# A change to a kernel

A Trainium2 kernel in Tile for eight cores. Each change is traced through the code before it is run; then its result is given, and at the end why.

## The inputs

From the reference program:

~~~python
kernel_name = 'mk_recurrent_d1_jaxref_r8_22ec8c'
~~~

The reference program's inputs, by name, type and shape, before any split over the cores:

~~~text
L0_attn_x: bfloat16 [4, 1024, 128]
L0_attn_Wqkv: bfloat16 [384, 128]
L0_attn_Wout: bfloat16 [128, 128]
L0_ffn_wqkv: bfloat16 [2, 128, 1536]
L0_ffn_q_scale: bfloat16 [2, 64]
L0_ffn_k_scale: bfloat16 [2, 64]
L0_ffn_wo: bfloat16 [2, 512, 128]
L0_ffn_ln_g: bfloat16 [2, 128]
L0_ffn_ln_b: bfloat16 [2, 128]
L0_ffn_w1: bfloat16 [2, 128, 682]
L0_ffn_b1: bfloat16 [2, 682]
L0_ffn_w2: bfloat16 [2, 341, 128]
L0_ffn_b2: bfloat16 [2, 128]
~~~

## The kernel

This version passes the check below.

~~~python
import contextlib
import numpy as np
import ml_dtypes
import concourse.bass as bass
from concourse import mybir
AF = mybir.ActivationFunctionType
ALU = mybir.AluOpType
BF = mybir.dt.bfloat16
H = mybir.dt.float16
F32 = mybir.dt.float32
I32 = mybir.dt.int32
TK = 640
HID = 341
B_START = 384
KC = ((0, 384), (384, 640))
QC = ((64, 384), (384, 640))
WINS = ((0, 1, 2, 3, 4), (5, 6, 7, 8))
TILES = ((0, 1, 2), (3, 4))
CH = (128, 128, 85)
def input_shard_spec():
    return {"L0_attn_x": (("core_a", "core_b"), None, None)}
def _tables():
    t = np.arange(TK, dtype=np.float64)
    half = np.arange(0, 64, 2, dtype=np.float64)
    ang = (1.0 / 10000.0 ** (half / 64.0))[:, None] * t[None, :]
    base = (half + 0.4 * 64) / (1.4 * 64)
    s = base[:, None] ** ((t - TK // 2) / 32.0)[None, :]
    rep = lambda m: np.tile(m, (4, 1))
    rot = np.stack([rep(np.cos(ang)), rep(np.sin(ang))], 1).astype(np.float16)
    stab = np.stack([rep(s), rep(1.0 / s)], 1).astype(np.float32)
    inv8 = 1.0 / 10000.0 ** (np.arange(0, 8, 2, dtype=np.float64) / 8.0)
    d = np.arange(128) % 8
    ang8 = inv8[d // 2][:, None] * t[None, :]
    sign = np.where(d % 2 == 0, -1.0, 1.0)[:, None]
    rope = np.stack([np.cos(ang8), np.sin(ang8) * sign], 1).astype(np.float16)
    NEG = -1.0e30
    r = np.arange(64)[:, None]
    c = np.arange(64)[None, :]
    band = np.concatenate([np.where(r >= c, 0.0, NEG), np.where(r <= c, 0.0, NEG)], 0)
    blk1 = np.where((r <= c) & (r // 32 == c // 32), 0.0, NEG)
    blk = np.concatenate([blk1, blk1], 0)
    eye = np.eye(128)
    sw = np.arange(128) ^ 1
    perm = np.zeros((128, 128))
    perm[np.arange(128), sw] = 1.0
    cen = eye - 1.0 / 128
    clo = cen.copy()
    clo[64:] = 0
    chi = cen.copy()
    chi[:64] = 0
    hot = np.zeros((128, 4))
    hot[np.arange(128), np.arange(128) // 32] = 1.0
    m4 = np.zeros((128, 4))
    m4[np.arange(128), (np.arange(128) % 32) // 8] = 1.0
    sel = np.zeros((128, 4, 128))
    for k in range(4):
        for h in range(4):
            sel[4 * k + h, k, 32 * h:32 * h + 32] = 1.0
    cb = np.concatenate([eye, band, blk, hot, m4, sel.reshape(128, 512)], 1).astype(ml_dtypes.bfloat16)
    ch = np.concatenate([eye, clo, chi, perm], 1).astype(np.float16)
    return rot, stab, rope, cb, ch
def kernel(tc, ins, outs):
    nc = tc.nc
    rot_np, stab_np, rope_np, cb_np, ch_np = _tables()
    rot_d = nc.inline_tensor(rot_np, name="rot_tab")
    stab_d = nc.inline_tensor(stab_np, name="stab_tab")
    rope_d = nc.inline_tensor(rope_np, name="rope_tab")
    cb_d = nc.inline_tensor(cb_np, name="cb_tab")
    ch_d = nc.inline_tensor(ch_np, name="ch_tab")
    V, S, G, P = nc.vector, nc.scalar, nc.gpsimd, nc.tensor
    SY = nc.sync
    with contextlib.ExitStack() as es:
        cst = es.enter_context(tc.sbuf_pool(name="cst", bufs=1))
        pools = [es.enter_context(tc.psum_pool(name=f"ps{i}", bufs=b)) for i, b in enumerate((4, 3, 1))]
        cache = {}
        def tl(name, shape, dt):
            if name not in cache:
                cache[name] = cst.tile(list(shape), dt, name=name)
            return cache[name]
        def bank(i, shape=(128, 512), dt=F32):
            return pools[i].tile(list(shape), dt, name=f"pb{i}")
        x = ins["L0_attn_x"]
        xab = tl("xab", [128, 2, 5, 128], BF)
        G.memset(xab[0:64, 0, 0, :], 0.0)
        SY.dma_start(out=xab[:, 1, :, :], in_=x[0, B_START:1024, :].rearrange("(j p) c -> p j c", p=128))
        S.dma_start(out=xab[:, 0, 1:5, :], in_=x[0, 64:576, :].rearrange("(j p) c -> p j c", p=128))
        SY.dma_start(out=xab[64:128, 0, 0, :], in_=x[0, 0:64, :])
        prow = tl("prow", [4, 64], BF)
        SY.dma_start(out=prow[0:2, :], in_=ins["L0_ffn_q_scale"][:, :])
        SY.dma_start(out=prow[2:4, :], in_=ins["L0_ffn_k_scale"][:, :])
        cb = tl("cb", [128, 776], BF)
        S.dma_start(out=cb[:], in_=cb_d[:, :])
        ident, band, blkm = cb[:, 0:128], cb[:, 128:192], cb[:, 192:256]
        hot, m4c = cb[:, 256:260], cb[:, 260:264]
        sel16 = cb[0:16, 264:776].rearrange("p (k d) -> p k d", k=4)
        ch = tl("ch", [128, 512], H)
        SY.dma_start(out=ch[:], in_=ch_d[:, :])
        identh, clo, chi, perm = (ch[:, 128 * i:128 * i + 128] for i in range(4))
        wst = tl("wst", [128, 2, 512], BF)
        wv = [tl(f"wv{l}", [128, 512], BF) for l in range(2)]
        SY.dma_start(out=wst[:].rearrange("p a b -> p (a b)"), in_=ins["L0_ffn_wqkv"][0, :, 0:1024])
        rot = tl("rot", [128, 2, TK], H)
        S.dma_start(out=rot[:], in_=rot_d[:, :, :])
        lrow = tl("lrow", [2, 3, 128], BF)
        for i, nm in enumerate(["L0_ffn_ln_g", "L0_ffn_ln_b", "L0_ffn_b2"]):
            SY.dma_start(out=lrow[:, i, :], in_=ins[nm][:, :])
        b1row = tl("b1row", [2, 682], BF)
        SY.dma_start(out=b1row[:], in_=ins["L0_ffn_b1"][:, :])
        S.dma_start(out=wv[0][:], in_=ins["L0_ffn_wqkv"][0, :, 1024:1536])
        stab = tl("stab", [128, 2, TK], F32)
        SY.dma_start(out=stab[:], in_=stab_d[:, :, :])
        wo, w1, w2 = [], [], []
        for l in range(2):
            wo.append(tl(f"wo{l}", [128, 4, 128], BF))
            w1.append(tl(f"w1{l}", [128, 682], BF))
            w2.append(tl(f"w2{l}", [128, 3, 128], BF))
        wa = tl("wa", [128, 4, 128], BF)
        rope = tl("rope", [128, 2, TK], H)
        def load_layer(l):
            SY.dma_start(out=wo[l][:], in_=ins["L0_ffn_wo"][l].rearrange("(c p) d -> p c d", p=128))
            SY.dma_start(out=w1[l][:], in_=ins["L0_ffn_w1"][l])
            SY.dma_start(out=w2[l][:, 0:2, :], in_=ins["L0_ffn_w2"][l, 0:256, :].rearrange("(c p) d -> p c d", p=128))
            SY.dma_start(out=w2[l][0:85, 2, :], in_=ins["L0_ffn_w2"][l, 256:341, :])
        load_layer(0)
        SY.dma_start(out=wa[:, 0:3, :], in_=ins["L0_attn_Wqkv"][:, :].rearrange("(c p) d -> p c d", p=128))
        SY.dma_start(out=wa[:, 3, :], in_=ins["L0_attn_Wout"][:, :])
        SY.dma_start(out=rope[:], in_=rope_d[:, :, :])
        SY.dma_start(out=wv[1][:], in_=ins["L0_ffn_wqkv"][1, :, 1024:1536])
        load_layer(1)
        hotone = tl("hotone", [128, 1], BF)
        V.memset(hotone[:], 1.0)
        fl2 = tl("fl2", [128, 2], F32)
        V.memset(fl2[:], 1.0)
        V.memset(fl2[0:64, 0:1], 0.0)
        vt, vs = {}, {}
        for l in range(2):
            for s in range(2):
                n = len(TILES[s])
                vt[l, s] = tl(f"vt{l}{s}", [128, n, 8, 65], H)
                vs[l, s] = tl(f"vs{l}{s}", [128, 2, 8, 65], H)
                G.memset(vt[l, s][:, :, :, 64:65], 1.0)
        G.memset(vt[1, 0][0:64, 0, :, :], 0.0)
        def rsqrt(out, v, n, tag, E=None):
            E = E or V
            sh = tl(f"rs_i{tag}", [128, n], I32)
            y = tl(f"rs_y{tag}", [128, n], F32)
            t = tl(f"rs_t{tag}", [128, n], F32)
            V.tensor_scalar(sh[:], v.bitcast(I32), 1, None, op0=ALU.logical_shift_right)
            V.tensor_scalar(y[:].bitcast(I32), sh[:], -1.0, float(0x5F3759DF), op0=ALU.mult, op1=ALU.add)
            if E is G:
                hv = tl(f"rs_h{tag}", [128, n], F32)
                V.tensor_scalar(hv[:], v, -0.5, None, op0=ALU.mult)
                for k in range(2):
                    G.tensor_tensor(t[:], y[:], y[:], op=ALU.mult)
                    G.tensor_tensor(t[:], t[:], hv[:], op=ALU.mult)
                    G.tensor_scalar(t[:], t[:], 1.5, None, op0=ALU.add)
                    G.tensor_tensor(out if k == 1 else y[:], t[:], y[:], op=ALU.mult)
                return
            for k in range(2):
                V.tensor_tensor(t[:], y[:], y[:], op=ALU.mult)
                V.scalar_tensor_tensor(t[:], t[:], -0.5, v, op0=ALU.mult, op1=ALU.mult)
                V.scalar_tensor_tensor(out if k == 1 else y[:], t[:], 1.5, y[:], op0=ALU.add, op1=ALU.mult)
        half = V.snap(V.partition_id() % 2)
        xt = tl("xt", [128, 5, 128], BF)
        V.tensor_copy(xt[:].unsqueeze(1), xab[:, bass.ds(half, 1), :, :])
        flag = tl("flag", [128, 1], F32)
        V.tensor_copy(flag[:], fl2[:, bass.ds(half, 1)])
        V.tensor_copy(vt[0, 0][:, 0, :, 64:65], flag[:].unsqueeze(1).broadcast_to([128, 8, 1]))
        hT, xT = {}, {}
        for l in range(2):
            for s in range(2):
                n = KC[s][1] - KC[s][0]
                hT[l, s] = tl(f"hT{l}{s}", [128, n + 1], H)
                xT[l, s] = tl(f"xT{l}{s}", [128, n], H)
        G.memset(hT[0, 0][64:128, 0:1], 0.0)
        for s in range(2):
            k0, k1 = KC[s]
            n, nt, j0 = k1 - k0, len(TILES[s]), TILES[s][0]
            st = tl(f"st{s}", [128, nt, 6], F32)
            mv = tl(f"mv{s}", [128, nt, 2], F32)
            for j in range(nt):
                V.bn_stats(st[:, j, :], xt[:, j0 + j, :])
            for j in range(nt):
                V.bn_aggr(mv[:, j, :], st[:, j, :])
            vv = tl(f"vv{s}", [128, nt], F32)
            V.tensor_scalar(vv[:], mv[:, :, 1], 1e-5, None, op0=ALU.add)
            rs0 = tl(f"lnr{s}", [128, nt], F32)
            rsqrt(rs0[:], vv[:], nt, f"ln{s}")
            if s == 0:
                V.tensor_tensor(rs0[:, 0:1], rs0[:, 0:1], flag[:], op=ALU.mult)
            xn = tl(f"xn{s}", [128, nt, 128], H)
            pt = bank(s, (128, n), H)
            for j in range(nt):
                V.tensor_scalar(xn[:, j, :], xt[:, j0 + j, :], mv[:, j, 0:1], rs0[:, j:j + 1], op0=ALU.subtract, op1=ALU.mult)
                P.transpose(pt[:, 128 * j:128 * j + 128], xn[:, j, :], identh)
            if s == 0:
                V.tensor_copy(hT[0, 0][64:128, 1:n + 1], pt[64:128, 0:n])
            else:
                V.tensor_copy(hT[0, 1][64:128, 1:n], pt[64:128, 0:n - 1])
                G.tensor_copy(hT[0, 1][64:128, 0:1], hT[0, 0][64:128, 384:385])
            S.copy(hT[0, s][0:64, 0:n], pt[0:64, 0:n])
            S.copy(xT[0, s][:], pt[:, 0:n])
        pc = bank(1)
        prx = tl("prx", [4, 2, 4, 32], BF)
        for hh in range(2):
            V.tensor_copy(prx[:, hh], prow[:, 32 * hh:32 * hh + 32].unsqueeze(1).broadcast_to([4, 4, 32]))
            P.matmul(pc[:, 4 * hh:4 * hh + 4], lhsT=prx[:, hh].rearrange("p a b -> p (a b)"), rhs=ident[0:4, 0:4], start=True, stop=True)
        for i in range(3):
            P.matmul(pc[:, 8 + 2 * i:10 + 2 * i], lhsT=lrow[:, i, :], rhs=ident[0:2, 0:2], start=True, stop=True)
        qsc = tl("qsc", [128, 14], F32)
        V.tensor_copy(qsc[:], pc[:, 0:14])
        qsn = tl("qsn", [128, 4], F32)
        V.tensor_scalar(qsn[:], pc[:, 4:8], -1.0, None, op0=ALU.mult)
        lnb = tl("lnb", [128, 2], BF)
        V.tensor_copy(lnb[:], pc[:, 10:12])
        rtab = {}
        def make_rtab(l):
            for kk in range(2):
                c0 = qsc[:, 2 * kk + l:2 * kk + l + 1]
                c1 = qsc[:, 4 + 2 * kk + l:5 + 2 * kk + l]
                c1n = qsn[:, 2 * kk + l:2 * kk + l + 1]
                r = tl(f"rtab{l}{kk}", [128, 2, 2, TK], H)
                rtab[l, kk] = r
                for i, (tb, cc) in enumerate([(0, c0), (0, c1), (1, c0), (1, c1n)]):
                    if l == 0 and kk == 0:
                        S.activation(r[:, i // 2, i % 2, :], rot[:, tb, :], AF.Copy, scale=cc)
                    else:
                        V.tensor_scalar(r[:, i // 2, i % 2, :], rot[:, tb, :], cc, None, op0=ALU.mult)
        wqk = []
        def prep_w(l):
            r = tl(f"wqk{l}", [128, 2, 2, 256], BF)
            for kk in (1, 0):
                for hh in range(2):
                    (V if l == 0 else G).tensor_copy(r[:, kk, hh, :].rearrange("p (h i) -> p h i", i=32),
                                  wst[:, kk, :].rearrange("p (h i) -> p h i", i=64)[:, :, 32 * hh:32 * hh + 32])
            wqk.append(r)
        w1g, b1c = [], []
        def prep_ffn(l):
            wg = tl(f"w1g{l}", [128, 682], H)
            G.tensor_scalar(wg[:], w1[l][:], qsc[:, 8 + l:9 + l], None, op0=ALU.mult)
            w1g.append(wg)
            pb = bank(1)
            for i in range(6):
                off = (i // 3) * HID + (i % 3) * 128
                m = CH[i % 3]
                P.matmul(pb[0:m, i:i + 1], lhsT=b1row[:, off:off + m], rhs=ident[0:2, l:l + 1], start=True, stop=False)
                P.matmul(pb[0:m, i:i + 1], lhsT=w1[l][:, off:off + m], rhs=lnb[:, l:l + 1], start=False, stop=True)
            bc = tl(f"b1c{l}", [128, 6], F32)
            for i in range(2):
                V.tensor_copy(bc[:, 3 * i:3 * i + 2], pb[:, 3 * i:3 * i + 2])
                V.tensor_copy(bc[0:85, 3 * i + 2:3 * i + 3], pb[0:85, 3 * i + 2:3 * i + 3])
            b1c.append(bc)
        b2r = tl("b2r", [2, 128], BF)
        sel1 = tl("sel1", [2, 128], BF)
        ro = {}
        xm = {}
        acts_e, acts_g = ([], []), ([], [])
        for l in range(2):
            for s in range(2):
                n = KC[s][1] - KC[s][0]
                ro[l, s, 1, 0] = tl(f"rk{l}{s}0", [128, 2, (384, 320)[s]], BF)
                ro[l, s, 1, 1] = tl(f"rk{l}{s}1", [128, 2, (384, 320)[s]], BF)
                ro[l, s, 0, 0] = tl(f"rq{s}0", [128, 2, n], BF)
                ro[l, s, 0, 1] = tl(f"rq{s}1", [128, 2, n], BF)
                xm[l, s] = tl(f"xm{l}{s}", [128, 1 + QC[s][1] - QC[s][0]], H)
        for g in range(2):
            G.memset(ro[1, 0, 1, g][:, :, 0:64], 0.0)
        for l in range(2):
            G.memset(xm[l, 0][:, 0:1], 0.0)
        def attention(l, s):
            k0, k1 = KC[s]
            q0, q1 = QC[s]
            nk, nq = k1 - k0, q1 - q0
            nt = len(TILES[s])
            h = hT[l, s]
            start = {0: q0 - k0, 1: (q0 - k0 if l else 0)}
            raw, sq, sm = {}, {}, {}
            order = [(1, 0), (0, 0), (1, 1), (0, 1)]
            for (kk, g) in order:
                a = start[kk]
                rw = tl(f"raw{s}{kk}{g}", [128, 2, nk], H)
                for hh in range(2):
                    ps = bank(s)
                    P.matmul(ps[:, a:nk], lhsT=wqk[l][:, kk, hh, 128 * g:128 * g + 128], rhs=h[:, a:nk], start=True, stop=True)
                    S.copy(rw[:, hh, a:nk], ps[:, a:nk])
                raw[kk, g] = rw
                q_ = tl(f"sq{s}{kk}{g}", [128, 2, nk], BF)
                if a:
                    G.memset(q_[:, :, 0:a], 1.0)
                V.tensor_tensor(q_[:, :, a:nk], rw[:, :, a:nk], rw[:, :, a:nk], op=ALU.mult)
                sq[kk, g] = q_
                yield
            pn = bank(s)
            for j in range(nt):
                for kk in range(2):
                    for g in range(2):
                        for hh in range(2):
                            c = 16 * j + 8 * kk + 4 * g
                            P.matmul(pn[:, c:c + 4], lhsT=sq[kk, g][:, hh, 128 * j:128 * j + 128], rhs=hot, start=hh == 0, stop=hh == 1)
            n2 = tl(f"n2{s}", [128, 16 * nt], F32)
            V.tensor_scalar(n2[:], pn[:, 0:16 * nt], 1e-24, None, op0=ALU.max)
            rn = tl(f"rn{s}", [128, 16 * nt], BF)
            rsqrt(rn[:], n2[:], 16 * nt, f"qk{s}", G)
            yield
            for j in range(nt):
                pv = bank(s)
                r0 = 64 if (l == 1 and s == 0 and j == 0) else 0
                P.matmul(pv[r0:128, :], lhsT=h[:, 128 * j + r0:128 * j + 128], rhs=wv[l][:], start=True, stop=True)
                S.copy(vt[l, s][r0:128, j, :, 0:64], pv[r0:128, :].rearrange("p (h d) -> p h d", h=8))
            if s == 0:
                SY.dma_start(out=vs[l, 0][0:64], in_=vt[l, 0][64:128, 0:2])
                SY.dma_start(out=vs[l, 0][64:128], in_=vt[l, 0][0:64, 1:3])
            else:
                SY.dma_start(out=vs[l, 1][0:64, 0], in_=vt[l, 0][64:128, 2])
                SY.dma_start(out=vs[l, 1][0:64, 1], in_=vt[l, 1][64:128, 0])
                SY.dma_start(out=vs[l, 1][64:128], in_=vt[l, 1][0:64])
            yield
            for (kk, g) in order:
                a = start[kk]
                A = tl(f"mA{s}{kk}{g}", [128, 2, nk], H)
                B = tl(f"mB{s}{g}", [128, 2, nk], H)
                C = A
                tab = rtab[l, kk]
                V.tensor_tensor(A[:, :, a:nk], raw[kk, g][:, :, a:nk], tab[:, 0, :, k0 + a:k1], op=ALU.mult)
                V.tensor_tensor(B[:, :, a:nk], raw[kk, g][:, :, a:nk], tab[:, 1, :, k0 + a:k1], op=ALU.mult)
                (G if g else V).tensor_tensor(C[:, :, a:nk], A[:, :, a:nk], B[:, ::-1, a:nk], op=ALU.add)
                sm[kk, g] = C
            prt = bank(s, (16, nk), BF)
            for j in range(nt):
                P.transpose(prt[:, 128 * j:128 * j + 128], rn[:, 16 * j:16 * j + 16], ident)
            rnT = tl(f"rnT{s}", [16, nk], BF)
            S.copy(rnT[:], prt[:])
            yield
            pe = {}
            kofs = 0 if s == 0 else 64
            nw = len(WINS[s])
            for g in range(2):
                for kk in (1, 0):
                    a = start[kk]
                    pr = bank(s)
                    P.matmul(pr[:, a:nk], lhsT=sel16[:, 2 * kk + g, :], rhs=rnT[:, a:nk], start=True, stop=True)
                    rs = tl(f"rs{s}{kk}", [128, nk], BF)
                    V.tensor_tensor(rs[:, a:nk], pr[:, a:nk], stab[:, kk, k0 + a:k1], op=ALU.mult)
                    of = kofs if kk else 0
                    V.tensor_tensor(ro[l, s, kk, g][:, :, of + a:of + nk], sm[kk, g][:, :, a:nk], rs[:, a:nk].unsqueeze(1).broadcast_to([128, 2, nk - a]), op=ALU.mult)
                if s == 1:
                    G.tensor_copy(ro[l, 1, 1, g][:, :, 0:64], ro[l, 0, 1, g][:, :, 320:384])
                yield
                n = 64 * nw
                for hs in ((0, 1, 2, 3),) if s == 0 else ((0, 1), (2, 3)):
                    pss = {i: bank(s) for i in hs}
                    for i in hs:
                        P.matmul(pss[i][:, 0:n], lhsT=ident, rhs=band.unsqueeze(1).broadcast_to([128, nw, 64]), start=True, stop=True)
                    for wi, w in enumerate(WINS[s]):
                        kc = 64 * w - (0 if s == 0 else 320)
                        qc = 64 * (w + 1) - k0
                        for hh in range(2):
                            for i in hs:
                                rr = slice(32 * i, 32 * i + 32)
                                P.matmul(pss[i][:, 64 * wi:64 * wi + 64], lhsT=ro[l, s, 1, g][rr, hh, kc:kc + 128], rhs=ro[l, s, 0, g][rr, hh, qc:qc + 64],
                                         start=False, stop=True, skip_group_check=True, tile_position=(32 * i, 0))
                    for i in hs:
                        e = tl(f"pe{s}{g}{i}", [128, n], BF)
                        acts_e[l].append(S.activation(e[:], pss[i][:, 0:n], AF.Exp, scale=8.0))
                        pe[g, i] = e
                yield
            yield "B"
            oT = tl(f"oT{s}", [128, 4, nq], H)
            def av(ji):
                j = TILES[s][ji]
                po = [bank(s) for _ in range(2)]
                lo = 64 if j == 0 else 0
                for g in range(2):
                    for i in range(4):
                        for half_ in ((1,) if j == 0 else (0, 1)):
                            w = 2 * j - 1 + half_
                            wi = w - WINS[s][0]
                            if half_:
                                v_ = vt[l, s][:, ji, 4 * g + i, :]
                            else:
                                v_ = vs[l, s][:, ji - 1 if s == 0 else ji, 4 * g + i, :]
                            P.matmul(po[g][64 * half_:64 * half_ + 64, 65 * i:65 * i + 65], lhsT=pe[g, i][:, 64 * wi:64 * wi + 64], rhs=v_, start=True, stop=True)
                rd = tl(f"rd{s}{ji}", [128, 2, 4, 1], F32)
                ot = tl(f"ot{s}{ji}", [128, 2, 4, 64], H)
                for g in range(2):
                    pov = po[g][lo:128, 0:260].rearrange("p (h d) -> p h d", h=4)
                    V.reciprocal(rd[lo:128, g], pov[:, :, 64:65])
                    V.tensor_tensor(ot[lo:128, g], pov[:, :, 0:64], rd[lo:128, g].broadcast_to([128 - lo, 4, 64]), op=ALU.mult)
                return ot, lo
            def back(ji, ot, lo):
                j = TILES[s][ji]
                m = 128 - lo
                ptr = bank(s, (128, 4, 128), H)
                for c in range(4):
                    P.transpose(ptr[:, c, 0:m], ot[lo:128, c // 2, 2 * (c % 2):2 * (c % 2) + 2, :].rearrange("p a b -> p (a b)"), identh[lo:128, lo:128])
                c0 = 128 * j + lo - q0
                S.copy(oT[:, :, c0:c0 + m], ptr[:, :, 0:m])
            prev = None
            for ji in range(nt):
                cur = av(ji)
                if prev is not None:
                    back(ji - 1, *prev)
                prev = cur
                yield
            back(nt - 1, *prev)
            pm = bank(s)
            for c in range(4):
                P.matmul(pm[:, 0:nq], lhsT=wo[l][:, c, :], rhs=oT[:, c, :], start=c == 0, stop=False)
            P.matmul(pm[:, 0:nq], lhsT=identh, rhs=xT[l, s][:, q0 - k0:nk], start=False, stop=True)
            V.tensor_copy(xm[l, s][:, 1:1 + nq], pm[:, 0:nq])
            if s == 0:
                V.tensor_copy(xm[l, 1][:, 0:1], pm[:, nq - 1:nq])
            yield
        def ffn(l, s):
            k0, k1 = KC[s]
            q0, q1 = QC[s]
            nq = q1 - q0
            nt = len(TILES[s])
            z = xm[l, s]
            pc_ = bank(s)
            P.matmul(pc_[:, 0:nq], lhsT=clo, rhs=z[:, 1:1 + nq], start=True, stop=False)
            P.matmul(pc_[:, 0:nq], lhsT=chi, rhs=z[:, 0:nq], start=False, stop=True)
            s2 = tl(f"s2{s}", [128, nq], BF)
            S.activation(s2[:], pc_[:, 0:nq], AF.Square)
            hc = tl(f"hc{s}", [128, nq], H)
            S.copy(hc[:], pc_[:, 0:nq])
            tiles = [(j, max(128 * j, q0), 128 * j + 128) for j in TILES[s]]
            pvv = bank(s)
            for ji, (j, a, b) in enumerate(tiles):
                P.matmul(pvv[128 - (b - a):128, ji:ji + 1], lhsT=s2[:, a - q0:b - q0], rhs=hotone[:], start=True, stop=True)
            va = tl(f"va{s}", [128, nt], F32)
            if s == 0:
                V.memset(va[0:64, 0:1], 1.0)
                V.tensor_scalar(va[64:128, 0:1], pvv[64:128, 0:1], 1.0 / 128, 1e-5, op0=ALU.mult, op1=ALU.add)
                V.tensor_scalar(va[:, 1:3], pvv[:, 1:3], 1.0 / 128, 1e-5, op0=ALU.mult, op1=ALU.add)
            else:
                V.tensor_scalar(va[:], pvv[:, 0:nt], 1.0 / 128, 1e-5, op0=ALU.mult, op1=ALU.add)
            rsd = tl(f"rsd{s}", [128, nt], H)
            rsqrt(rsd[:], va[:], nt, f"f{s}", G)
            yield
            prs = bank(s)
            for ji, (j, a, b) in enumerate(tiles):
                lo = 128 - (b - a)
                P.matmul(prs[:, a - q0:b - q0], lhsT=rsd[lo:128, ji:ji + 1].broadcast_to([b - a, 128]), rhs=identh[lo:128, lo:128], start=True, stop=True)
            hn = tl(f"hn{s}", [128, nq], H)
            V.tensor_tensor(hn[:], prs[:, 0:nq], hc[:], op=ALU.mult)
            yield
            acts = []
            for c in range(3):
                m = CH[c]
                pg, pa = bank(s), bank(s)
                P.matmul(pg[0:m, 0:nq], lhsT=w1g[l][:, HID + 128 * c:HID + 128 * c + m], rhs=hn[:], start=True, stop=True)
                P.matmul(pa[0:m, 0:nq], lhsT=w1g[l][:, 128 * c:128 * c + m], rhs=hn[:], start=True, stop=True)
                gl = tl(f"gl{s}{c % 2}", [128, nq], BF)
                acts_g[l].append(S.activation(gl[0:m], pg[0:m, 0:nq], AF.Gelu, bias=b1c[l][0:m, 3 + c:4 + c]))
                ac = tl(f"ac{s}{c}", [128, nq], BF)
                V.scalar_tensor_tensor(ac[0:m], pa[0:m, 0:nq], b1c[l][0:m, c:c + 1], gl[0:m], op0=ALU.add, op1=ALU.mult)
                acts.append(ac)
                yield
            if l == 0:
                px = bank(s)
                for c in range(3):
                    P.matmul(px[:, 0:nq], lhsT=w2[0][0:CH[c], c, :], rhs=acts[c][0:CH[c], :], start=c == 0, stop=False)
                P.matmul(px[:, 0:nq], lhsT=identh, rhs=z[:, 1:1 + nq], start=False, stop=True)
                b2c = qsc[:, 12:13]
                h1 = hT[1, s]
                o = q0 - k0
                if s == 0:
                    V.memset(h1[64:128, 64:65], 0.0)
                    V.tensor_scalar(hT[1, 1][64:128, 0:1], px[64:128, nq - 1:nq], b2c[64:128], None, op0=ALU.add)
                V.tensor_scalar(h1[64:128, o + 1:o + nq], px[64:128, 0:nq - 1], b2c[64:128], None, op0=ALU.add)
                S.activation(h1[0:64, o:o + nq], px[0:64, 0:nq], AF.Identity, bias=b2c[0:64])
                S.activation(xT[1, s][:, o:o + nq], px[:, 0:nq], AF.Identity, bias=b2c)
                yield
                return
            py = bank(s, (128, nt, 128))
            th = tl(f"th{s}", [128, nt, 128], BF)
            u = tl(f"u{s}", [128, nt, 128], BF)
            rs_ = res[s]
            for ji, (j, a, b) in enumerate(tiles):
                lo = 128 - (b - a)
                o = py[lo:128, ji, :]
                for c in range(3):
                    P.matmul(o, lhsT=acts[c][0:CH[c], a - q0:b - q0], rhs=w2[1][0:CH[c], c, :], start=c == 0, stop=False)
                P.matmul(o, lhsT=z[:, 1 + a - q0:1 + b - q0], rhs=ident, start=False, stop=False)
                P.matmul(o, lhsT=sel1[:, 0:b - a], rhs=b2r[:], start=False, stop=True)
            parts = [(slice(0, 128), slice(0, 2))] if s else [(slice(64, 128), slice(0, 1)), (slice(0, 128), slice(1, 3))]
            for pp, js in parts:
                jx = slice(TILES[s][0] + js.start, TILES[s][0] + js.stop)
                S.activation(th[pp, js, :], py[pp, js, :], AF.Tanh, scale=0.5)
                V.scalar_tensor_tensor(u[pp, js, :], th[pp, js, :], 1.0, py[pp, js, :], op0=ALU.add, op1=ALU.mult)
                V.tensor_tensor(u[pp, js, :], u[pp, js, :], shalf[s][pp, js, :], op=ALU.mult)
                V.tensor_tensor(rs_[pp, js, :], u[pp, js, :], xt[pp, jx, :], op=ALU.add)
            yield
        waT = tl("waT", [128, 4, 128], BF)
        waP = tl("waP", [128, 2, 128], BF)
        shalf = [tl(f"shalf{s}", [128, len(TILES[s]), 128], H) for s in range(2)]
        res = [tl(f"res{s}", [128, len(TILES[s]), 128], BF) for s in range(2)]
        G.memset(res[0][0:64, 0, :], 0.0)
        def branch_w():
            pw = bank(2)
            for c in range(4):
                P.matmul(pw[:, 128 * c:128 * c + 128], lhsT=wa[:, c, :], rhs=ident, start=True, stop=True)
            V.tensor_copy(waT[:], pw[:].rearrange("p (c d) -> p c d", c=4))
            pw2 = bank(2)
            for c in range(2):
                P.matmul(pw2[:, 128 * c:128 * c + 128], lhsT=wa[:, c, :], rhs=perm, start=True, stop=True)
            V.tensor_copy(waP[:], pw2[:, 0:256].rearrange("p (c d) -> p c d", c=2))
        def branch(s):
            k0, k1 = KC[s]
            q0, q1 = QC[s]
            nq = q1 - q0
            nt = len(TILES[s])
            xq = xT[0, s][:, q0 - k0:k1 - k0]
            br = []
            for c in range(2):
                ta = tl(f"bta{s}{c}", [128, 2, nq], H)
                for i in range(2):
                    pp = bank(2)
                    P.matmul(pp[:, 0:nq], lhsT=(waT, waP)[i][:, c, :], rhs=xq, start=True, stop=True)
                    V.tensor_tensor(ta[:, i, :], pp[:, 0:nq], rope[:, i, q0:q1], op=ALU.mult)
                rr_ = tl(f"brot{s}{c}", [128, nq], H)
                G.tensor_tensor(rr_[:], ta[:, 0, :], ta[:, 1, :], op=ALU.add)
                br.append(rr_)
                yield
            qx = tl(f"qx{s}", [128, 4, nq], H)
            for j in range(4):
                V.tensor_scalar(qx[:, j, :], br[0][:], m4f[:, j:j + 1], None, op0=ALU.mult)
            bv = tl(f"bv{s}", [128, nt, 16, 9], H)
            G.memset(bv[:, :, :, 8:9], 1.0)
            pvb = bank(2, (128, nt, 128))
            tiles = [(j, max(128 * j, q0), 128 * j + 128) for j in TILES[s]]
            for ji, (j, a, b) in enumerate(tiles):
                P.matmul(pvb[128 - (b - a):128, ji, :], lhsT=xT[0, s][:, a - k0:b - k0], rhs=waT[:, 2, :], start=True, stop=True)
            parts = [(slice(0, 128), slice(0, 2))] if s else [(slice(64, 128), slice(0, 1)), (slice(0, 128), slice(1, 3))]
            for pp, js in parts:
                S.copy(bv[pp, js, :, 0:8], pvb[pp, js, :].rearrange("p j (h d) -> p j h d", h=16))
            yield
            boT = tl(f"boT{s}", [128, nq], BF)
            for ji, (j, a, b) in enumerate(tiles):
                lo = 128 - (b - a)
                bp = tl(f"bp{ji % 2}", [128, 4, 4, 64], BF)
                for g in range(4):
                    ps = bank(2, (128, 4, 64))
                    P.matmul(ps[lo:128], lhsT=ident[lo:128, lo:128], rhs=blkm[lo:128].unsqueeze(1).broadcast_to([128 - lo, 4, 64]), start=True, stop=True)
                    for p_ in range(lo // 64, 2):
                        c0 = 128 * j + 64 * p_ - q0
                        P.matmul(ps[64 * p_:64 * p_ + 64], lhsT=br[1][32 * g:32 * g + 32, c0:c0 + 64], rhs=qx[32 * g:32 * g + 32, :, c0:c0 + 64], start=False, stop=True, skip_group_check=True, tile_position=(32 * g, 64 * p_))
                    acts_e[s].append(S.activation(bp[lo:128, g], ps[lo:128], AF.Exp, scale=float(8 ** -0.5)))
                yield
                bo = tl(f"bo{s}{ji}", [128, 128], H)
                for p_ in range(lo // 64, 2):
                    pp = slice(64 * p_, 64 * p_ + 64)
                    po = bank(2, (128, 16, 9))
                    for hd in range(16):
                        P.matmul(po[pp, hd, :], lhsT=bp[pp, hd // 4, hd % 4, :], rhs=bv[pp, ji, hd, :], start=True, stop=True)
                    rd = tl(f"brd{s}{ji}{p_}", [128, 16, 1], F32)
                    V.reciprocal(rd[pp], po[pp, :, 8:9])
                    V.tensor_tensor(bo[pp, :].rearrange("p (h d) -> p h d", h=16), po[pp, :, 0:8], rd[pp].broadcast_to([64, 16, 8]), op=ALU.mult)
                pbt = bank(2, (128, 128), H)
                P.transpose(pbt[:, lo:128], bo[lo:128, :], identh[lo:128, lo:128])
                S.copy(boT[:, a - q0:b - q0], pbt[:, lo:128])
                yield
            pso = bank(2, (128, nt, 128))
            for ji, (j, a, b) in enumerate(tiles):
                P.matmul(pso[128 - (b - a):128, ji, :], lhsT=boT[:, a - q0:b - q0], rhs=waT[:, 3, :], start=True, stop=True)
            for pp, js in parts:
                S.activation(shalf[s][pp, js, :], pso[pp, js, :], AF.Copy, scale=0.5)
            yield
        m4f = tl("m4f", [128, 4], F32)
        prep_w(0)
        make_rtab(0)
        V.tensor_copy(m4f[:], m4c)
        def until_b(g_):
            for y in g_:
                if y == "B":
                    return
                yield
        def chain(*gens):
            for g_ in gens:
                if callable(g_):
                    g_()
                else:
                    yield from g_
                yield
        def mix(*gens):
            live = list(gens)
            while live:
                for it in list(live):
                    for _ in range(it[1]):
                        try:
                            next(it[0])
                        except StopIteration:
                            live.remove(it)
                            break
        def late():
            SY.dma_start(out=wst[:].rearrange("p a b -> p (a b)"), in_=ins["L0_ffn_wqkv"][1, :, 0:1024])
            make_rtab(1)
            prep_w(1)
            prep_ffn(1)
            V.tensor_copy(b2r[:], lrow[:, 2, :])
            V.tensor_copy(sel1[:], ident[0:2, 1:2].broadcast_to([2, 128]))
        at = {(l, s): attention(l, s) for l in range(2) for s in range(2)}
        def go(*gens):
            for g_ in gens:
                for _ in g_:
                    pass
        go(until_b(at[0, 0]), until_b(at[0, 1]))
        prep_ffn(0)
        late()
        go(at[0, 0], ffn(0, 0), at[0, 1], ffn(0, 1))
        go(until_b(at[1, 0]), until_b(at[1, 1]))
        branch_w()
        go(branch(0))
        go(at[1, 0], ffn(1, 0), branch(1), at[1, 1], ffn(1, 1))
        nosync = mybir.DependencyInfo(mybir.DependencyClass.NoSync, mybir.DependencyReason.DATA)
        for first, second in ((acts_e[0], acts_g[0]), (acts_g[0], acts_e[1]), (acts_e[1], acts_g[1])):
            for i2 in second:
                for i1 in first:
                    tc.add_manual_dep(i2.ins, i1.ins.name, nosync, reason="table order")
        ev = [tl(f"every{s}", [128, 8, len(TILES[s]) * 128], BF) for s in range(2)]
        with tc.collective(replica_groups=[list(range(8))], shared_outs=[ev[0][:], ev[1][:]], sems=2) as cc:
            for s in range(2):
                cc.remote_dma_broadcast_einops(ev[s][:], res[s][:].rearrange("p j c -> p (j c)"), remote_sem=cc.sems[s], repeat="R p f -> S p R f")
            for s in range(2):
                cc.wait_inc(cc.sems[s], 16, acquire=[ev[s][:]])
        out = outs[0]
        for s in range(2):
            for b in range(4):
                eng = SY if b % 2 == 0 else S
                a_ = ev[s][:, 2 * b, :].rearrange("p (j c) -> p j c", c=128)
                b_ = ev[s][:, 2 * b + 1, :].rearrange("p (j c) -> p j c", c=128)
                if s == 0:
                    eng.dma_start(out=out[b, 0:64, :], in_=a_[64:128, 0, :])
                    eng.dma_start(out=out[b, 64:320, :].rearrange("(j p) c -> p j c", p=128), in_=a_[:, 1:3, :])
                    eng.dma_start(out=out[b, 576:640, :], in_=b_[64:128, 1, :])
                    eng.dma_start(out=out[b, 640:768, :], in_=b_[:, 2, :])
                else:
                    eng.dma_start(out=out[b, 320:576, :].rearrange("(j p) c -> p j c", p=128), in_=a_[:])
                    eng.dma_start(out=out[b, 768:1024, :].rearrange("(j p) c -> p j c", p=128), in_=b_[:])
~~~

## The check

Each version is built for the chip and then run in the instruction-level simulator with its race detector on. The run must end, and the outputs must be finite and agree with the reference within bounds. A version can fail by a data race, a semaphore race, a deadlock, NaN or inf, wrong values, a read of memory that it has not written, or a refusal by the build. The simulator fills memory that was never written with NaN and refuses most reads of bytes that still belong to an earlier tile. Tile gives a tile its slot at its first write; tiles of one tag take their slots in the order in which the code first writes them, while other ready work may be reordered; a deadlock over slots is found when the kernel is built.

## Change 1, to the kernel above

~~~diff
--- before.py
+++ after.py
@@ -148,18 +148,37 @@
             V.tensor_scalar(sh[:], v.bitcast(I32), 1, None, op0=ALU.logical_shift_right)
             V.tensor_scalar(y[:].bitcast(I32), sh[:], -1.0, float(0x5F3759DF), op0=ALU.mult, op1=ALU.add)
             if E is G:
-                hv = tl(f"rs_h{tag}", [128, n], F32)
-                V.tensor_scalar(hv[:], v, -0.5, None, op0=ALU.mult)
-                for k in range(2):
-                    G.tensor_tensor(t[:], y[:], y[:], op=ALU.mult)
-                    G.tensor_tensor(t[:], t[:], hv[:], op=ALU.mult)
-                    G.tensor_scalar(t[:], t[:], 1.5, None, op0=ALU.add)
-                    G.tensor_tensor(out if k == 1 else y[:], t[:], y[:], op=ALU.mult)
+                e = tl(f"rs_e{tag}", [128, n], F32)
+                G.tensor_tensor(t[:], y[:], y[:], op=ALU.mult)
+                G.tensor_tensor(e[:], t[:], v, op=ALU.mult)
+                G.tensor_scalar(t[:], e[:], 0.375, -1.25, op0=ALU.mult, op1=ALU.add)
+                G.tensor_tensor(t[:], t[:], e[:], op=ALU.mult)
+                G.tensor_scalar(t[:], t[:], 1.875, None, op0=ALU.add)
+                G.tensor_tensor(out, t[:], y[:], op=ALU.mult)
                 return
             for k in range(2):
                 V.tensor_tensor(t[:], y[:], y[:], op=ALU.mult)
                 V.scalar_tensor_tensor(t[:], t[:], -0.5, v, op0=ALU.mult, op1=ALU.mult)
                 V.scalar_tensor_tensor(out if k == 1 else y[:], t[:], 1.5, y[:], op0=ALU.add, op1=ALU.mult)
+        qsc = tl("qsc", [128, 8], F32)
+        qsn = tl("qsn", [128, 4], F32)
+        lnc = tl("lnc", [128, 6], F32)
+        lnb = tl("lnb", [128, 2], BF)
+        prx = tl("prx", [4, 2, 4, 32], BF)
+        def scale_columns():
+            pc = bank(1)
+            for hh in range(2):
+                V.tensor_copy(prx[:, hh], prow[:, 32 * hh:32 * hh + 32].unsqueeze(1).broadcast_to([4, 4, 32]))
+                P.matmul(pc[:, 4 * hh:4 * hh + 4], lhsT=prx[:, hh].rearrange("p a b -> p (a b)"), rhs=ident[0:4, 0:4], start=True, stop=True)
+            V.tensor_copy(qsc[:], pc[:, 0:8])
+            V.tensor_scalar(qsn[:], pc[:, 4:8], -1.0, None, op0=ALU.mult)
+        def ln_columns():
+            pc = bank(1)
+            for i in range(3):
+                P.matmul(pc[:, 2 * i:2 + 2 * i], lhsT=lrow[:, i, :], rhs=ident[0:2, 0:2], start=True, stop=True)
+            V.tensor_copy(lnc[:], pc[:, 0:6])
+            V.tensor_copy(lnb[:], pc[:, 2:4])
+        scale_columns()
         half = V.snap(V.partition_id() % 2)
         xt = tl("xt", [128, 5, 128], BF)
         V.tensor_copy(xt[:].unsqueeze(1), xab[:, bass.ds(half, 1), :, :])
@@ -200,19 +219,6 @@
                 G.tensor_copy(hT[0, 1][64:128, 0:1], hT[0, 0][64:128, 384:385])
             S.copy(hT[0, s][0:64, 0:n], pt[0:64, 0:n])
             S.copy(xT[0, s][:], pt[:, 0:n])
-        pc = bank(1)
-        prx = tl("prx", [4, 2, 4, 32], BF)
-        for hh in range(2):
-            V.tensor_copy(prx[:, hh], prow[:, 32 * hh:32 * hh + 32].unsqueeze(1).broadcast_to([4, 4, 32]))
-            P.matmul(pc[:, 4 * hh:4 * hh + 4], lhsT=prx[:, hh].rearrange("p a b -> p (a b)"), rhs=ident[0:4, 0:4], start=True, stop=True)
-        for i in range(3):
-            P.matmul(pc[:, 8 + 2 * i:10 + 2 * i], lhsT=lrow[:, i, :], rhs=ident[0:2, 0:2], start=True, stop=True)
-        qsc = tl("qsc", [128, 14], F32)
-        V.tensor_copy(qsc[:], pc[:, 0:14])
-        qsn = tl("qsn", [128, 4], F32)
-        V.tensor_scalar(qsn[:], pc[:, 4:8], -1.0, None, op0=ALU.mult)
-        lnb = tl("lnb", [128, 2], BF)
-        V.tensor_copy(lnb[:], pc[:, 10:12])
         rtab = {}
         def make_rtab(l):
             for kk in range(2):
@@ -222,10 +228,7 @@
                 r = tl(f"rtab{l}{kk}", [128, 2, 2, TK], H)
                 rtab[l, kk] = r
                 for i, (tb, cc) in enumerate([(0, c0), (0, c1), (1, c0), (1, c1n)]):
-                    if l == 0 and kk == 0:
-                        S.activation(r[:, i // 2, i % 2, :], rot[:, tb, :], AF.Copy, scale=cc)
-                    else:
-                        V.tensor_scalar(r[:, i // 2, i % 2, :], rot[:, tb, :], cc, None, op0=ALU.mult)
+                    V.tensor_scalar(r[:, i // 2, i % 2, :], rot[:, tb, :], cc, None, op0=ALU.mult)
         wqk = []
         def prep_w(l):
             r = tl(f"wqk{l}", [128, 2, 2, 256], BF)
@@ -237,7 +240,7 @@
         w1g, b1c = [], []
         def prep_ffn(l):
             wg = tl(f"w1g{l}", [128, 682], H)
-            G.tensor_scalar(wg[:], w1[l][:], qsc[:, 8 + l:9 + l], None, op0=ALU.mult)
+            G.tensor_scalar(wg[:], w1[l][:], lnc[:, l:l + 1], None, op0=ALU.mult)
             w1g.append(wg)
             pb = bank(1)
             for i in range(6):
@@ -462,7 +465,7 @@
                 for c in range(3):
                     P.matmul(px[:, 0:nq], lhsT=w2[0][0:CH[c], c, :], rhs=acts[c][0:CH[c], :], start=c == 0, stop=False)
                 P.matmul(px[:, 0:nq], lhsT=identh, rhs=z[:, 1:1 + nq], start=False, stop=True)
-                b2c = qsc[:, 12:13]
+                b2c = lnc[:, 4:5]
                 h1 = hT[1, s]
                 o = q0 - k0
                 if s == 0:
@@ -605,14 +608,16 @@
             for g_ in gens:
                 for _ in g_:
                     pass
-        go(until_b(at[0, 0]), until_b(at[0, 1]))
+        def tail(l, s):
+            return chain(at[l, s], ffn(l, s))
+        go(until_b(at[0, 0]))
+        ln_columns()
         prep_ffn(0)
+        go(tail(0, 0))
         late()
-        go(at[0, 0], ffn(0, 0), at[0, 1], ffn(0, 1))
-        go(until_b(at[1, 0]), until_b(at[1, 1]))
+        go(at[1, 0])
         branch_w()
-        go(branch(0))
-        go(at[1, 0], ffn(1, 0), branch(1), at[1, 1], ffn(1, 1))
+        go(branch(0), ffn(1, 0), until_b(at[0, 1]), tail(0, 1), at[1, 1], branch(1), ffn(1, 1))
         nosync = mybir.DependencyInfo(mybir.DependencyClass.NoSync, mybir.DependencyReason.DATA)
         for first, second in ((acts_e[0], acts_g[0]), (acts_g[0], acts_e[1]), (acts_e[1], acts_g[1])):
             for i2 in second:
~~~

### Trace

1. The hunks in order.
   - `rsqrt` G branch: `rs_h` becomes `rs_e`, and two Newton passes become one higher-order step on GpSimd.
   - `qsc` shrinks from 14 columns to 8, `lnc` [128, 6] is new, and `prx`, `qsn`, `lnb` move up. `scale_columns` and `ln_columns` each take a `pb1` bank, and the first is called before `half`.
   - The old `pc` block goes.
   - `make_rtab` runs on VectorE only.
   - `prep_ffn` reads `lnc[:, l:l + 1]`, and `b2c` is `lnc[:, 4:5]`.
   - The emission order becomes at(0,0) to B, `ln_columns`, `prep_ffn(0)`, tail(0,0), `late`, at(1,0), `branch_w`, branch(0), ffn(1,0), at(0,1), ffn(0,1), at(1,1), branch(1), ffn(1,1). The manual-dependency loop is unchanged.

2. Is the new polynomial right? With e = v·y², the lines give t = 0.375e − 1.25, then t·e + 1.875, then times y. That is y(15/8 − 10e/8 + 3e²/8), the third-order step for 1/sqrt. At e = 1 the factor is 0.375 − 1.25 + 1.875 = 1. The bit seed is within about 3.5 %, so e is off by about 0.07 and the result by (5/16)·0.07³, about 1e-4. The outputs are `rn` in bf16 (rounding about 4e-3) and `rsd` in fp16 (about 5e-4), so the error sits below their rounding. At the floor v = 1e-24, y is near 1e12 and y² near 1e24, which fp32 holds.

3. Operands of that step: `v` is `n2[:]` or `va[:]`, both SBUF F32, so GpSimd touches no PSUM. `n2` is written whole from `pn[:, 0:16 * nt]`. For `s == 0`, `va[0:64, 0:1]` is memset and the rest is written by two `tensor_scalar` calls. `rs_e` is written in full before it is read. In-place `t` is elementwise on the same partitions. The two-operation `G.tensor_scalar` takes plain immediates; the Trainium skill does not list that form per engine, which leaves a small doubt and no printed conflict.

4. Column indices. `scale_columns` writes `pc` columns 0:4 and 4:8. `make_rtab` reads 2kk+l (0 to 3), 4+2kk+l (4 to 7) and `qsn` 0 to 3, all inside 8. `ln_columns` writes 0:2 (g), 2:4 (b), 4:6 (b2). `lnb` copies 2:4, `lnc[:, l]` is g, and `lnc[:, 4:5]` is b2 of layer 0, formerly 12. Every matmul in these banks has `start=True, stop=True` on disjoint columns, so cleared written-bits spoil no open group.

5. Writers before readers. `prow`, `cb` and `lrow` loads stand above both helpers. `ln_columns()` precedes `prep_ffn(0)`, and `tail(0, 0)` follows both. `late()` comes after ffn(0,0) but before at(1,0), so `wqk[1]`, `rtab[1, kk]`, `w1g[1]`, `b1c[1]`, `b2r` and `sel1` exist for their readers. Its `wst` reload follows the `prep_w(0)` reads in trace order, so Tile orders the overwrite.

6. The generators. `until_b` returns at "B" while `at` still holds the generator, so `tail` resumes the same body. `chain` tests `callable(g_)`, false for a generator. `go(at[1, 0])` passes over the "B" value. The arguments of the long `go` are lazy, so `until_b(at[0, 1])` finishes before `tail(0, 1)`.

7. Do halves cross correctly? At(0,1) reads `ro[0, 0, 1, g]`, named `rk00*`, while at(1,0) writes `rk10*`. It also reads `vt[0, 0]`, distinct from `vt[1, 0]`. The reused names `rq{s}`, `raw{s}`, `pe{s}`, `mA{s}`, `rs{s}` and `oT{s}` carry s, and `xm[l, s]` is one tile per layer and half, so layer 1 of half 0 does not overwrite live data of half 1. `hT[1, 1][64:128, 0:1]` comes from ffn(0,0), and columns 1 onward from ffn(0,1), before at(1,1). `xm[1, 1][:, 0:1]` comes from at(1,0) before ffn(1,1).

8. Can the table-order edges close a cycle? `acts_e[0]` holds the Exps of at(0,0), at(0,1) and branch(0); every Gelu in `acts_g[0]` waits for them. So ffn(0,0)'s Gelu waits for at(0,1), emitted much later. Ancestors of at(0,1)'s Exp are `hT[0, 1]`, `wqk[0]`, `rtab[0]`, `rk00*`, its own tiles and `pb1` banks. None descends from ffn(0,0) or at(1,0). Branch(0) needs `xT[0, 0]`, `wa`, `rope` and `pb2` only.

9. The next edge: at(1,0)'s Exps wait for ffn(0,1)'s Gelus. These need at(0,1)'s tail, `xm[0, 1]` (column 0 from at(0,0)), and `w1g[0]`. The Gelus and at(0,1)'s tail use `pb1`; nothing comes from at(1,0). Then ffn(1,0)'s Gelus wait for at(1,1) and branch(1). At(1,1) needs at(1,0)'s `rk10*` and `vt[1, 0]`, both written before B, and ffn(0,1)'s outputs. Branch(1) follows branch(0) in `pb2`, and `bp{ji % 2}` is freed by branch(0)'s matmuls. No edge returns to ffn(1,0).

10. Slots. `pb0` has 4: at(1,0) may fill all four with `pss` and sit until ffn(0,1)'s Gelus, but those take only `pb1`. Similarly, ffn(0,0) with `pg`, `pa` for c = 0 and 1 fills four while at(0,1) proceeds in `pb1`. `pb1` first-write order is scale, LN half 1, ln, `prep_ffn(0)`, `prep_ffn(1)`, at(0,1), ffn(0,1), at(1,1), ffn(1,1). Both preps need only weights, `lnc`, `lnb` and `ident`, so neither stalls behind ffn(0,0). Within at(0,1), pairs of `pss` use two of three slots. `pb2` has one slot, and each tile there is read out before the next is written. Had any `pb0` tile of half 1 existed, the held slots would matter; `bank(s)` excludes it.

11. Late consumers: branch(0) writes `shalf[0]` ahead of ffn(1,0), and branch(1) writes `shalf[1]` ahead of ffn(1,1). `res` tiles are complete before the collective, which is untouched. Space barely moves: `rs_e` replaces `rs_h`, and `lnc` offsets the smaller `qsc`.

12. Weighing: no fault has been established. The riskiest new access is the wait of the early-emitted ffn(0,0) Gelus on later-emitted at(0,1) Exps; `return pools[i].tile(...)` with separate pools per half, and the s-suffixed names, keep it acyclic. The remaining doubts are the builder's treatment of these longer forward edges and the fused GpSimd operation. The forecast is a pass.

Verdict before the run: it passes the check (chance of passing: 83 in 100).

### Result

The version passed the check.

## Why change 1 passed

A near version deadlocked:

~~~text
concourse.bass_interp.DeadlockException: Deadlock detected!
Tile pb2_1890 (needed by I-1891, InstMatmult from kernel.py::523) is waiting for a slot of tag 'pb2' (without tag= or offset=, a tile's tag is its name) of pool 'ps2' (bufs=1); all of that tag's slots are held by pb2_1353.
Tile pb0_1109 (needed by I-1111, InstMatmult from kernel.py::455) is waiting for a slot of tag 'pb0' (without tag= or offset=, a tile's tag is its name) of pool 'ps0' (bufs=4); all of that tag's slots are held by pb0_1097, pb0_1098, pb0_1103, pb0_1104.
[cut]
~~~

From that version to this one:

~~~diff
--- before.py
+++ after.py
@@ -616,7 +616,7 @@
         go(tail(0, 0))
         late()
-        go(until_b(at[1, 0]), tail(1, 0))
+        go(at[1, 0])
         branch_w()
-        go(branch(0), until_b(at[0, 1]), tail(0, 1), until_b(at[1, 1]), branch(1), tail(1, 1))
+        go(branch(0), ffn(1, 0), until_b(at[0, 1]), tail(0, 1), at[1, 1], branch(1), ffn(1, 1))
         nosync = mybir.DependencyInfo(mybir.DependencyClass.NoSync, mybir.DependencyReason.DATA)
         for first, second in ((acts_e[0], acts_g[0]), (acts_g[0], acts_e[1]), (acts_e[1], acts_g[1])):
~~~

The riskiest place is the emission order of `branch(0)` and `ffn(1, 0)`. The line that keeps it right is `go(branch(0), ffn(1, 0), ...)`.

The near version emitted `tail(1, 0)`, hence `ffn(1, 0)`, before `branch(0)`. There `ffn(1, 0)` reads `shalf[s]` before any write is traced, so `branch(0)`'s `S.activation(shalf[s][pp, js, :], pso[pp, js, :], ...)` must follow that read. The read follows `ffn(1, 0)`'s Gelus, and the manual edge from `acts_e[1]` to `acts_g[1]` holds those until `branch(1)`'s Exps. `branch(1)` needs `pb2`, which has one buffer, still held by `branch(0)`'s `pso`. That closes the cycle.

The message fits. `pb2_1890`, wanted by a matmul, waits on `pb2_1353`. `pb0_1109` waits on four `pb0` tiles, matching the third `pg` behind two `pg`/`pa` pairs whose Gelus are held. Counted from the diff's hunk headers, line 455 is `ffn`'s `pg` matmul and line 523 is `branch`'s `pp` matmul. The layer of the `pb0` tile and the halves of the `pb2` tiles are not printed; the cycle above gives them as `ffn(1, 0)`, `branch(0)` and `branch(1)`.

In this version the write comes first, so `pso` is released without `ffn(1, 0)`. Base code also ran `go(branch(0))` before `ffn(1, 0)`. The rule comes from the code (dependencies follow trace order, one `pb2` slot) and the message. The build found the deadlock, so no program reached a chip.

The trace in hindsight. The forecast was right. Step 11 named the protecting order, "branch(0) writes `shalf[0]` ahead of ffn(1,0)", but only as a matter of late consumers. It did not follow what the reverse order does: a write held behind a read while `pso` keeps the only `pb2` slot. Step 12 placed the greatest risk instead on `ffn(0, 0)`'s Gelus waiting for `at(0, 1)`. Step 8 is false in "`wa`, `rope` and `pb2` only": `branch(0)` also needs `m4f`, `perm`, `ident`, `identh` and `blkm`; its list of ancestors of `at(0, 1)`'s Exp likewise leaves out the constants `sel16`, `stab`, `hot`, `band` and `ident`. All of these are available, so its finding stands. The pass settles for the build and the simulator step 3's doubt about the two-operation `G.tensor_scalar` and step 12's about forward edges.

To carry over. When emission order changes under manual table-order edges, check that each producer's write is traced before its consumer's read: a late write must wait for that read, and can hold a single-buffer PSUM slot that the edge's source needs.
